# Embedding look-ups, pairwise bilinear field interactions and a three-layer network

A Trainium2 kernel in raw Bass, and a series of changes to it. Each change is traced through the code, then its result is given.

The batch is cut into four blocks of 256, and 32 field embeddings are handled as 16 tiles of two fields, which gives 64 look-ups. Pool gathers most look-ups into the rings `nat` and `nat01` and the tensor engine transposes them into `rows` by way of `t_ps`, while three early look-ups are made by one-hot products. A Python `Plan`, built before the kernel, fixes one order of 248 pieces (doubles and passes) that the tensor, vector and scalar queues all follow, with transposes, quads and folds attached to pieces. The tensor engine multiplies rows by pair kernels into `u_ps`, the vector engine multiplies by the partner rows, and the products are summed either by `add_up` matmuls into `z_ps` or by scalar-engine accumulation into `z_nat`. Semaphores count look-ups, pieces, products, quads and evacuations, and a three-layer network over `zT` ends the kernel.

## The inputs

The reference program's inputs, by name, type and shape:

~~~text
dense_ctx: float32 [1024, 16]
ids: int32 [1024, 32]
tbl_0: float32 [1250, 64]
tbl_1: float32 [12500, 64]
tbl_2: float32 [12500, 64]
tbl_3: float32 [1250, 64]
tbl_4: float32 [125000, 64]
tbl_5: float32 [1250, 64]
tbl_6: float32 [1000, 64]
tbl_7: float32 [12500, 64]
tbl_8: float32 [12500, 64]
tbl_9: float32 [1250, 64]
tbl_10: float32 [12500, 64]
tbl_11: float32 [1250, 64]
tbl_12: float32 [125000, 64]
tbl_13: float32 [125000, 64]
tbl_14: float32 [1000, 64]
tbl_15: float32 [1000, 64]
tbl_16: float32 [12500, 64]
tbl_17: float32 [1000, 64]
tbl_18: float32 [12500, 64]
tbl_19: float32 [1000, 64]
tbl_20: float32 [12500, 64]
tbl_21: float32 [1000, 64]
tbl_22: float32 [1250, 64]
tbl_23: float32 [1000, 64]
tbl_24: float32 [1250, 64]
tbl_25: float32 [1250, 64]
tbl_26: float32 [1000, 64]
tbl_27: float32 [1000, 64]
tbl_28: float32 [1250, 64]
tbl_29: float32 [1000, 64]
tbl_30: float32 [1000, 64]
tbl_31: float32 [1000, 64]
W_top1: float32 [512, 512]
b_top1: float32 [512]
W_top2: float32 [512, 256]
b_top2: float32 [256]
W_top3: float32 [256, 1]
L0_rec_kernel: float32 [64, 496, 64]
~~~

## The kernel

This version passes the check below.

~~~python
import numpy as np
import concourse.bass as bass
from concourse import mybir
from contextlib import ExitStack
BATCH, FIELDS, EMBED, DENSE = 1024, 32, 64, 16
PAIRS = FIELDS * (FIELDS - 1) // 2
HID1, HID2 = 512, 256
P = 128
TILES = FIELDS // 2
SIZE = 256
BLOCKS = BATCH // SIZE
SUBS = SIZE // P
K_ORDER = []
for tile in range(TILES):
    K_ORDER += [((tile, s), (tile, s + 1)) for s in range(0, tile - 1, 2)]
    if tile % 4 == 3:
        K_ORDER.append(((tile - 2, tile - 3), (tile, tile - 1)))
    if tile % 8 == 7:
        K_ORDER.append((tile, None))
NK = len(K_ORDER)
IN_PASSES = [((tile, 0), (tile, 1)) for tile in range(2, TILES)]
DOUBLES = [double for double in K_ORDER if double not in IN_PASSES]
ND = len(DOUBLES)
QUADS = ND // 2
SLOTS = 16
ZGROUPS, ZROWS = 2, 4
NP = len(IN_PASSES) // 2 * SUBS
SUMS = 16
assert NK == 62 and ND == 48 and QUADS == 24 and NP == 14 and len(IN_PASSES) * 8 + DENSE == P
def k_of(d):
    return K_ORDER.index(DOUBLES[d])
def self_tile(tile, bank, half, side):
    return tile - 7 + 4 * side + 2 * bank + half
def z_row(d, bank, half, side):
    q, first = divmod(d, 2)
    column_tile = 32 * (2 * first + bank)
    return (side, column_tile + 2 * q + half) if q < SLOTS else (2, column_tile + 16 * side + 2 * (q - SLOTS) + half)
def pass_row(tile, bank, field):
    return 8 * (tile - 2) + 4 * bank + field
def tile_of(d):
    return DOUBLES[d][0] if DOUBLES[d][1] is None else DOUBLES[d][1][0]
def pass_of(j):
    return 2 + 2 * (j // SUBS), j % SUBS
URING, PRING, CRING, RING, LANES = 3, 8, 3, 8, 8
BURST = 4
def quads_behind(n):
    return range(max(0, n // 2 - 3), n // 2 - 1) if n % BURST == BURST - 1 else range(0)
LOOKED_UP = BLOCKS * TILES
SMALL, CHUNKS = 1000, 8
PART = SMALL // CHUNKS
BY_VECTOR = 6
BY_SCALAR = CHUNKS - BY_VECTOR
SPLIT = ((0, 112), (112, PART))
FIELD_AT = list(range(FIELDS))
for here, there in ((4, 14), (5, 15), (7, 17), (8, 19), (9, 21)):
    FIELD_AT[here], FIELD_AT[there] = there, here
FRONT = (2, 3, 0, 1, 4)
BY_PRODUCT = tuple(m for m, tile in enumerate(FRONT) if tile >= 2)
PRODUCTS, FIRST_SMALL = len(BY_PRODUCT), 4
def tile_at(m):
    b, tile = divmod(m, TILES)
    return b, FRONT[tile] if b == 0 and tile < len(FRONT) else tile
IN_Z_PS = BY_PRODUCT[1:]
def copied_first(m):
    return max([n + 1 for n in range(m) if (n in IN_Z_PS) == (m in IN_Z_PS)], default=0) if m < len(FRONT) else m
def rows_needed(b, tile):
    return b * TILES + max(FRONT.index(t) if b == 0 and t in FRONT else t for t in range(tile + 1)) + 1
def lane_count(m):
    return 32 * SUBS * (m // LANES + (m % LANES not in BY_PRODUCT))
AHEAD = 30
def pieces_in_front(m):
    return max(0, (4 * m - AHEAD) * (ND + NP) // (4 * TILES))
K_FIRST = [min(d for d, double in enumerate(K_ORDER) if (double[1] or double)[0] == tile) for tile in range(2, TILES)] + [NK]
K_AFTER_TILE = [max(0, tile - 3) for tile in range(2, TILES)]
START, GATHER, LANDING = 3.2, 1.25, 2.35
PIECE, QUAD, TURN, TRANSPOSE, COPY, FOLD, FILL, PRODUCT, COMPARE = 0.87, 0.87, 0.17, 0.33, 0.55, 0.5, 0.23, 3.5, 3.8
class Plan:
    def __init__(self):
        self.order, self.before, self.behind, self.quads, self.sums, self.folded = [], [], [], [], [], []
        self.fill = [0] * LOOKED_UP
        self.now, self.copied, self.issued, self.there, self.done, self.here = 5.6, 0, START, [], [], []
        self.open, self.passes, self.summed, self.folds, self.doubles, self.through, self.marks = [], 0, [], 0, 0, [0], [(0, 0, 0)]
        while self.doubles < BLOCKS * ND:
            self.step()
        while self.open:
            self.add_sums(SUMS, 0)
    def landed(self, m):
        while len(self.there) <= m:
            n = len(self.there)
            if n in BY_PRODUCT:
                self.there.append(6.0 + COMPARE * (tile_at(n)[1] - 1) - PRODUCT)
                continue
            self.issued = max(self.issued, self.done[n - RING] if n >= RING else 0, self.through[pieces_in_front(n)]) + 2 * SUBS * GATHER
            self.there.append(self.issued - GATHER + LANDING)
        return self.there[m]
    def count(self):
        m = len(self.done)
        return 2 if m >= TILES and m % 2 == 0 else 1
    def next_there(self):
        return self.landed(len(self.done) + self.count() - 1)
    def left(self):
        n = self.doubles
        while n < BLOCKS * ND and rows_needed(n // ND, tile_of(n % ND)) <= len(self.done):
            n += 1
        return n - self.doubles
    def pass_there(self):
        b, j = divmod(self.passes, NP)
        return b < BLOCKS and len(self.open) < CRING and rows_needed(b, pass_of(j)[0] + 1) <= len(self.done)
    def transpose(self, into):
        m, count = len(self.done), self.count()
        if self.next_there() > self.now:
            if m < len(FRONT) and m not in BY_PRODUCT:
                self.fill[m] = int(0.8 * (self.next_there() - self.now) / FILL)
            self.now = self.next_there()
        into.append((m, count))
        if m in BY_PRODUCT:
            self.now = max(self.now + PRODUCT, 6.0 + COMPARE * (tile_at(m)[1] - 1))
        else:
            self.now += TURN + TRANSPOSE * count
        self.done += [self.now] * count
        self.copied = self.now + COPY
    def step(self):
        left, more = self.left(), len(self.done) < LOOKED_UP
        if more and (left == 0 or left == 1 and len(self.done) < TILES):
            if self.next_there() > self.now and self.pass_there():
                self.add_pass()
                return
            self.transpose(self.here)
            if left == 0:
                if self.left() and self.pass_there():
                    self.add_pass()
                if len(self.done) < TILES or not self.left():
                    return
        self.add_double()
    def append(self, what):
        self.order.append(what)
        self.before.append(self.here)
        self.here = []
        self.behind.append([])
        self.quads.append(range(0))
        self.sums.append([])
        self.folded.append(None)
        self.now += PIECE
        self.through.append(self.now + PIECE)
        self.mark()
        self.add_sums(6 if len(self.open) == CRING or self.doubles >= (BLOCKS - 1) * ND else 4, 2)
    def mark(self, quads=0):
        self.marks.append((self.now, len(self.order), quads or self.marks[-1][2]))
    def in_front(self, m, part):
        first, last = (next(mark[0] for mark in self.marks if mark[1] == n * (ND + NP)) for n in (1, BLOCKS))
        due = first + (last - first) / (4 * (LOOKED_UP - TILES)) * (4 * (m - TILES) - AHEAD + part)
        return max(mark for mark in self.marks if mark[0] <= max(0, due))
    def add_double(self):
        n = self.doubles
        b, d = divmod(n, ND)
        if self.left() and rows_needed(b, tile_of(d)) == len(self.done):
            self.now = max(self.now, self.copied)
        self.append((b, d, None))
        self.doubles += 1
        if n % BURST == BURST - 1:
            if self.pass_there():
                self.add_pass()
            if self.pass_there() and len(self.open) < 2:
                self.add_pass()
            if len(self.done) < LOOKED_UP and self.next_there() <= self.now - 1.5:
                self.transpose(self.behind[-1])
            self.quads[-1] = quads_behind(n)
            self.now += TURN
            for quad in self.quads[-1]:
                self.now += QUAD
                self.mark(quad + 1)
            self.now += TURN
            if self.summed and len(self.order) > self.summed[0] + 3:
                self.summed.pop(0)
                self.folded[-1] = self.folds
                self.folds += 1
                self.now += FOLD
    def add_pass(self):
        b, j = divmod(self.passes, NP)
        self.append((b, None, j))
        self.open.append([len(self.order) - 1, b, j, 0])
        self.passes += 1
    def add_sums(self, count, distance):
        while count > 0 and self.open and self.open[0][0] <= len(self.order) - 1 - distance:
            n, b, j, first = self.open[0]
            end = min(SUMS, first + count)
            count -= end - first
            self.sums[-1].append((b, j, first, end))
            self.open[0][3] = end
            if end == SUMS:
                self.open.pop(0)
                if j == NP - 1:
                    self.summed.append(len(self.order))
PLAN = Plan()
AT = {what: n for n, what in enumerate(PLAN.order)}
PIECES = len(PLAN.order)
SELFS = [(b, d) for b, d, _ in PLAN.order if d is not None and DOUBLES[d][1] is None]
assert PIECES == len(AT) == BLOCKS * (ND + NP) and PLAN.folds == BLOCKS
def tower(nc, ids, first_ids, tables, kern, dense, w1, b1, w2, b2, w3, out):
    f32, f32r, u32 = mybir.dt.float32, mybir.dt.float32r, mybir.dt.uint32
    ALU, ACT = mybir.AluOpType, mybir.ActivationFunctionType
    with ExitStack() as ctx:
        def sb(name, shape, dt=f32):
            return ctx.enter_context(nc.sbuf_tensor(name, shape, dt))
        def pb(name, shape):
            return ctx.enter_context(nc.psum_tensor(name, shape, f32))
        def sem(name):
            return ctx.enter_context(nc.semaphore(name))
        k_sb = sb("k_sb", [P, NK, 2, P])
        rows = sb("rows", [P, TILES, BATCH])
        nat = sb("nat", [P, RING, SUBS, P])
        nat01 = sb("nat01", [P, 2, SUBS, 2, P])
        prod = sb("prod", [P, PRING, 2, 2, SIZE])
        with nc.sbuf_tensor("id_row", [1, 2 * SIZE * PRODUCTS], f32r) as id_row, nc.sbuf_tensor("one_row", [1, PART], f32r) as one_row:
            pass
        pass_prod = sb("pass_prod", [P, CRING, 2, 2, SIZE])
        z_nat = sb("z_nat", [P, 2, SUBS, P])
        zT = sb("zT", [P, ZROWS, BATCH])
        by_self = sb("by_self", [P, 2, 2, SIZE])
        w3_sb = sb("w3_sb", [P, HID2 // P])
        b1_sb = sb("b1_sb", [P, HID1 // P])
        b2_sb = sb("b2_sb", [P, HID2 // P])
        y_sb = sb("y_sb", [P, BATCH // 4])
        ids_sb = sb("ids_sb", [P, BATCH // P * FIELDS], u32)
        ident = sb("ident", [P, P])
        row_number = sb("row_number", [P, CHUNKS])
        sel = sb("sel", [P, 62])
        w1_sb, w2_sb = rows[:, :, 0:P], rows[:, 0:HID1 * HID2 // P // P, P:2 * P]
        def cols_of(b):
            return slice(b * SIZE, (b + 1) * SIZE)
        k_flat = k_sb.rearrange("p d s n -> p (d s n)")
        small = [rows[0:PART, n, 2 * SIZE:] for n in range(4)]
        ones = [rows[0:PART, 4 + n, 2 * SIZE:] for n in range(12)] + [zT[0:PART, n, 2 * SIZE:] for n in range(4)]
        for t in range(2, PRODUCTS):
            spare = k_flat[0:PART, (NK - 20 * (t - 1)) * 2 * P:(NK - 20 * (t - 2)) * 2 * P].rearrange("p (x n) -> p x n", n=2 * SIZE)
            small += [spare[:, CHUNKS + h] for h in range(2)]
            ones += [spare[:, c] for c in range(CHUNKS)]
        small = [table.rearrange("p (c n) -> p c n", c=CHUNKS) for table in small]
        one_line = prod.rearrange("p r b s n -> p (r b s n)")[0:1]
        small_ids = one_line[:, 0:2 * SIZE * PRODUCTS].bitcast(u32)
        id_numbers = prod.rearrange("p r b s n -> p (r b s n)")[0:PART, 20 * SIZE:20 * SIZE + 2 * SIZE * PRODUCTS].rearrange("p (t n) -> p t n", t=PRODUCTS)
        one_line = one_line[:, 8 * SIZE:8 * SIZE + PART]
        def h1T(g, cols):
            return k_flat[:, g * BATCH + cols.start:g * BATCH + cols.stop]
        def h2T(g, cols):
            return k_flat[:, (4 + g) * BATCH + cols.start:(4 + g) * BATCH + cols.stop]
        u_ps = pb("u_ps", [P, URING, 2, 2, SIZE])
        t_ps = pb("t_ps", [P, 2, SUBS, P])
        z_ps = pb("z_ps", [P, 2, SIZE])
        id_ps = [u_ps[0:PART, URING - 1, n].rearrange("p h n -> p (h n)") for n in range(2)]
        u_flat = u_ps.rearrange("p r h s n -> p (r h) (s n)")
        def h_ps(n):
            return u_flat[:, n % 6, :]
        ids_in, ident_zero, ident_ready = sem("ids_in"), sem("ident_zero"), sem("ident_ready")
        row_number_ready, ones_ready = sem("row_number_ready"), sem("ones_ready")
        distance_ready, ones_by_act = sem("distance_ready"), sem("ones_by_act")
        small_ids_in, small_table_in = sem("small_ids_in"), [sem(f"small_table_in{t}") for t in range(PRODUCTS)]
        one_line_ready, one_row_ready, ids_copied, id_row_ready, ids_spread = sem("one_line_ready"), sem("one_row_ready"), sem("ids_copied"), sem("id_row_ready"), sem("ids_spread")
        sel_zero, sel_ready = sem("sel_zero"), sem("sel_ready")
        gathered = [sem(f"gathered{s}") for s in range(LANES)]
        transposed, rows_ready, by_self_in = sem("transposed"), sem("rows_ready"), sem("by_self_in")
        k_in = [sem(f"k_in{n}") for n in range(TILES)]
        u_ready, prod_ready, summed, z_out = sem("u_ready"), sem("prod_ready"), sem("summed"), sem("z_out")
        z_zero, pass_summed, z_transposed, zT_out = sem("z_zero"), sem("pass_summed"), sem("z_transposed"), sem("zT_out")
        dense_in = [sem(f"dense_in{b}") for b in range(BLOCKS)]
        w1_in, w2_in, small_in = sem("w1_in"), sem("w2_in"), sem("small_in")
        h1_ps_ready, h1_ready, h2_ps_ready, h2_ready = sem("h1_ps_ready"), sem("h1_ready"), sem("h2_ps_ready"), sem("h2_ready")
        y_ps_ready, y_ready, stored = sem("y_ps_ready"), sem("y_ready"), sem("stored")
        def nat_of(m, s):
            b, tile = tile_at(m)
            return nat01[:, b % 2, s, tile, :] if tile < 2 else nat[:, m % RING, s, :]
        block_done = [max(AT[b, ND - 1, None], AT[b, None, NP - 1]) + 1 for b in range(BLOCKS)]
        block = ctx.enter_context(nc.Block())
        @block.gpsimd
        def _(pool):
            nc.gpsimd.memset(ident[:], 0.0).then_inc(ident_zero, 1)
            pool.wait_ge(ident_zero, 1)
            nc.gpsimd.affine_select(out=ident[:], in_=ident[:], compare_op=ALU.not_equal, fill=1.0, base=0,
                                    pattern=[[-1, P]], channel_multiplier=1).then_inc(ident_ready, 1)
            nc.gpsimd.iota(row_number[:], [[1, CHUNKS]], base=0, channel_multiplier=CHUNKS,
                           allow_small_or_imprecise_dtypes=True).then_inc(row_number_ready, 1)
            pool.wait_ge(ids_in, 16)
            for m in range(LOOKED_UP):
                if m in BY_PRODUCT:
                    continue
                b, tile = tile_at(m)
                if m >= LANES:
                    pool.wait_ge(transposed, m - LANES + 1)
                if tile == 0 and b >= 2:
                    pool.wait_ge(prod_ready, AT[b - 2, None, NP - 1] + 1)
                for n in range(SUBS):
                    for h in range(2):
                        _, pieces, quads = PLAN.in_front(m, 2 * n + h)
                        if pieces:
                            pool.wait_ge(u_ready, pieces)
                        if quads:
                            pool.wait_ge(summed, quads)
                        f = 2 * tile + h
                        col = (b * SUBS + n) * FIELDS + f
                        pool.indirect_dma_start(
                            nat_of(m, n)[:, h * EMBED:(h + 1) * EMBED], None, tables[f],
                            bass.IndirectOffsetOnAxis(ids_sb[:, col:col + 1], 0)).then_inc(gathered[m % LANES], 16)
            for m in range(LOOKED_UP - LANES, LOOKED_UP):
                pool.wait_ge(gathered[m % LANES], lane_count(m))
        @block.sync
        def _(sp):
            sp.dma_start(ids_sb[:], ids).then_inc(ids_in, 16)
            sp.dma_start(small_ids, first_ids).then_inc(small_ids_in, 16)
            def small_load(t):
                for h in range(2):
                    table = tables[FIRST_SMALL + 2 * t + h].rearrange("(p c) n -> p c n", c=CHUNKS)
                    for first, end in SPLIT:
                        sp.dma_start(small[2 * t + h][first:end], table[first:end]).then_inc(small_table_in[t], 16)
            for t in range(PRODUCTS):
                small_load(t)
            def by_self_load(n):
                b, d = SELFS[n]
                tile = DOUBLES[d][0]
                sp.wait_ge(rows_ready, b * TILES + tile + 1)
                if n > 0:
                    sp.wait_ge(prod_ready, AT[SELFS[n - 1] + (None,)] + 1)
                for bank in range(2):
                    for half in range(2):
                        t = self_tile(tile, bank, half, 0)
                        sp.dma_start(by_self[EMBED * half:EMBED * (half + 1), :, bank, :],
                                     rows[EMBED * (1 - bank):EMBED * (2 - bank), t:t + 5:4, cols_of(b)]).then_inc(by_self_in, 16)
            def dense_load(b):
                sp.dma_start(z_nat[:, b % 2, :, P - DENSE:P], dense[:, b * SUBS:(b + 1) * SUBS, :]).then_inc(dense_in[b], 16)
            for n, (first, end) in enumerate(zip(K_FIRST, K_FIRST[1:])):
                if K_AFTER_TILE[n] == 8:
                    by_self_load(0)
                if n == 0:
                    sp.wait_ge(gathered[FRONT.index(0)], lane_count(FRONT.index(0)))
                if K_AFTER_TILE[n]:
                    sp.wait_ge(transposed, K_AFTER_TILE[n])
                sp.dma_start(k_sb[:, first:end], kern[:, first:end]).then_inc(k_in[n + 2], 16)
            sp.dma_start(w3_sb[:], w3).then_inc(small_in, 16)
            sp.dma_start(b1_sb[:], b1).then_inc(small_in, 16)
            sp.dma_start(b2_sb[:], b2).then_inc(small_in, 16)
            sp.wait_ge(z_zero, 1)
            dense_load(0)
            dense_load(1)
            by_self_load(1)
            sp.wait_ge(prod_ready, block_done[0])
            sp.dma_start(w1_sb, w1).then_inc(w1_in, 16)
            sp.dma_start(w2_sb, w2).then_inc(w2_in, 16)
            for b in range(1, BLOCKS):
                by_self_load(2 * b)
                if b + 1 < BLOCKS:
                    sp.wait_ge(z_transposed, b)
                    dense_load(b + 1)
                by_self_load(2 * b + 1)
            sp.wait_ge(y_ready, 1)
            sp.dma_start(out.rearrange("o (k n) -> (o k) n", k=4), y_sb[0:P:32, :]).then_inc(stored, 16)
            sp.wait_ge(stored, 16)
        @block.scalar
        def _(act):
            def rows_out(m, count):
                b, tile = tile_at(m)
                act.wait_ge(transposed, m + count)
                if m in IN_Z_PS:
                    nc.scalar.activation(rows[:, tile, cols_of(b)], z_ps[:, 0], ACT.Copy).then_inc(rows_ready, 1)
                else:
                    nc.scalar.activation(rows[:, tile:tile + count, cols_of(b)],
                                         t_ps[:, 0:count].rearrange("p t n c -> p t (n c)"), ACT.Copy).then_inc(rows_ready, count)
            def add_along(b, j, first, end):
                tile, s = pass_of(j)
                if first == 0:
                    act.wait_ge(prod_ready, AT[b, None, j] + 1)
                for x in range(first, end):
                    bank, t, field = x // 8, x // 4 % 2, x % 4
                    row = pass_row(tile + t, bank, field)
                    of = pass_prod[:, (b * NP + j) % CRING, bank, t, field * EMBED:(field + 1) * EMBED]
                    op = nc.scalar.activation(of, of, ACT.Copy, accum_out=z_nat[:, b % 2, s, row:row + 1])
                if end == SUMS:
                    op.then_inc(pass_summed, 1)
            def z_evacuate(b, g):
                act.wait_ge(summed, b * QUADS + min(QUADS, (g + 1) * SLOTS))
                if g == 0:
                    nc.scalar.activation(zT[:, 0:2, cols_of(b)], z_ps[:], ACT.Copy).then_inc(z_out, 1)
                else:
                    nc.scalar.activation(zT[:, 2, cols_of(b)], z_ps[:, 0, :], ACT.Copy).then_inc(z_out, 1)
            def zT_evacuate(b):
                act.wait_ge(z_transposed, b + 1)
                nc.scalar.activation(zT[:, ZROWS - 1, cols_of(b)], t_ps[:, 0].rearrange("p n c -> p (n c)"), ACT.Copy).then_inc(zT_out, 1)
            act.wait_ge(ident_ready, 1)
            nc.scalar.activation(y_sb[:, 0:1], ident[:, 0:1], ACT.Copy)
            for t in range(PRODUCTS):
                act.wait_ge(ids_spread, t + 1)
                nc.scalar.activation(id_numbers[:, t], id_ps[t % 2], ACT.Copy).then_inc(ids_copied, 1)
            def make_ones(t):
                for c in range(BY_VECTOR, CHUNKS):
                    nc.scalar.activation(ones[t * CHUNKS + c], id_numbers[:, t], ACT.Abs, scale=-1.0, bias=row_number[0:PART, c:c + 1]).then_inc(distance_ready, 1)
                for c in range(BY_VECTOR, CHUNKS):
                    act.wait_ge(distance_ready, t * BY_SCALAR + c - BY_VECTOR + 1)
                    nc.scalar.activation(ones[t * CHUNKS + c], ones[t * CHUNKS + c], ACT.Relu, scale=-1.0, bias=1.0).then_inc(ones_by_act, 1)
            act.wait_ge(row_number_ready, 1)
            act.wait_ge(ids_copied, PRODUCTS)
            for t in range(2):
                make_ones(t)
            for n, (b, d, j) in enumerate(PLAN.order):
                for m, count in PLAN.before[n]:
                    if m == len(FRONT):
                        act.wait_ge(z_zero, 1)
                    rows_out(m, count)
                    if m in BY_PRODUCT[:-2]:
                        make_ones(BY_PRODUCT.index(m) + 2)
                for which in PLAN.sums[n]:
                    add_along(*which)
                for m, count in PLAN.behind[n]:
                    rows_out(m, count)
                for q in PLAN.quads[n]:
                    if q % QUADS in (SLOTS - 1, QUADS - 1):
                        z_evacuate(q // QUADS, q % QUADS // SLOTS)
                if PLAN.folded[n] is not None:
                    zT_evacuate(PLAN.folded[n])
            z_evacuate(BLOCKS - 1, ZGROUPS - 1)
            act.wait_ge(small_in, 48)
            def h1_out(n):
                m, cols = n % 4, slice(n // 4 * 512, (n // 4 + 1) * 512)
                act.wait_ge(h1_ps_ready, n + 1)
                nc.scalar.activation(h1T(m, cols), h_ps(n), ACT.Relu, bias=b1_sb[:, m:m + 1]).then_inc(h1_ready, 1)
            for n in range(8):
                h1_out(n)
            for n in range(4):
                m, cols = n % 2, slice(n // 2 * 512, (n // 2 + 1) * 512)
                act.wait_ge(h2_ps_ready, n + 1)
                nc.scalar.activation(h2T(m, cols), h_ps(8 + n), ACT.Relu, bias=b2_sb[:, m:m + 1]).then_inc(h2_ready, 1)
            act.wait_ge(y_ps_ready, 1)
            nc.scalar.activation(y_sb[0:97, :], h_ps(12)[0:97, 0:(BATCH // 4)], ACT.Copy).then_inc(y_ready, 1)
        @block.vector
        def _(dve):
            nc.vector.memset(one_line, 1.0).then_inc(one_line_ready, 1)
            nc.vector.memset(sel[:], 0.0).then_inc(sel_zero, 1)
            nc.vector.memset(z_nat[:], 0.0).then_inc(z_zero, 1)
            dve.wait_ge(one_line_ready, 1)
            nc.vector.tensor_copy(one_row[:], one_line).then_inc(one_row_ready, 1)
            dve.wait_ge(sel_zero, 1)
            nc.vector.memset(sel[0:EMBED, 30:31], 1.0).then_inc(sel_ready, 1)
            nc.vector.memset(sel[EMBED:P, 31:32], 1.0).then_inc(sel_ready, 1)
            dve.wait_ge(small_ids_in, 16)
            for t in range(PRODUCTS):
                part = slice(2 * SIZE * t, 2 * SIZE * (t + 1))
                nc.vector.tensor_copy(id_row[:, part], small_ids[:, part]).then_inc(id_row_ready, 1)
            dve.wait_ge(row_number_ready, 1)
            for n in range(PRODUCTS * CHUNKS):
                t, c = divmod(n, CHUNKS)
                if c >= BY_VECTOR:
                    continue
                dve.wait_ge(ids_copied, t + 1)
                for h in range(2):
                    half = slice(SIZE * h, SIZE * (h + 1))
                    nc.vector.tensor_scalar(ones[n][:, half], id_numbers[:, t, half], row_number[0:PART, c:c + 1], None, ALU.is_equal).then_inc(ones_ready, 1)
            def multiply_double(n, b, d):
                u, a = u_ps[:, n % URING], b * ND + d
                to = prod[:, a % PRING]
                dve.wait_ge(u_ready, n + 1)
                if a >= PRING:
                    dve.wait_ge(summed, (a - PRING) // 2 + 1)
                one, two = DOUBLES[d]
                if two is not None:
                    by = rows[:, one[1]:two[1] + 1:two[1] - one[1], cols_of(b)]
                    nc.vector.tensor_tensor(to, u, by.unsqueeze(1).to_broadcast([P, 2, 2, SIZE]), ALU.mult).then_inc(prod_ready, 1)
                else:
                    dve.wait_ge(by_self_in, 64 * (SELFS.index((b, d)) + 1))
                    nc.vector.tensor_tensor(to, u, by_self.rearrange("p s b n -> p b s n"), ALU.mult).then_inc(prod_ready, 1)
            def multiply_pass(n, b, j):
                u, k = u_ps[:, n % URING], b * NP + j
                dve.wait_ge(u_ready, n + 1)
                if k >= CRING:
                    dve.wait_ge(pass_summed, k - CRING + 1)
                by = nat01[:, b % 2, pass_of(j)[1]].rearrange("p t n -> p (t n)").unsqueeze(1).unsqueeze(1)
                nc.vector.tensor_tensor(pass_prod[:, k % CRING], u, by.to_broadcast([P, 2, 2, SIZE]), ALU.mult).then_inc(prod_ready, 1)
            for n, (b, d, j) in enumerate(PLAN.order):
                if d is not None:
                    multiply_double(n, b, d)
                else:
                    multiply_pass(n, b, j)
        @block.tensor
        def _(pe):
            def fill(n, count):
                if count and n >= URING:
                    pe.wait_ge(prod_ready, n - URING + 1)
                for _ in range(count):
                    nc.tensor.matmul(u_ps[:, n % URING, 0, 0, 0:P], ident[:], ident[:], start=True, stop=True)
            def transpose(m, count, folds):
                for t in range(m, m + count):
                    pe.wait_ge(gathered[t % LANES], lane_count(t))
                pe.wait_ge(rows_ready, copied_first(m))
                if folds:
                    pe.wait_ge(zT_out, folds)
                for t in range(count):
                    for s in range(SUBS):
                        op = nc.tensor.transpose(t_ps[:, t, s, :], nat_of(m + t, s), ident[:])
                op.then_inc(transposed, count)
            def spread_ids(t):
                pe.wait_ge(id_row_ready, t + 1)
                if t >= 2:
                    pe.wait_ge(ids_copied, t - 1)
                nc.tensor.matmul(id_ps[t % 2], one_row[:], id_row[:, 2 * SIZE * t:2 * SIZE * (t + 1)], start=True, stop=True).then_inc(ids_spread, 1)
            def look_up(m):
                t = tile_at(m)[1] - 2
                place = z_ps[:, 0] if m in IN_Z_PS else t_ps[:, 0].rearrange("p s n -> p (s n)")
                pe.wait_ge(small_table_in[t], 16 * len(SPLIT) * 2)
                if copied_first(m):
                    pe.wait_ge(rows_ready, copied_first(m))
                for c in range(CHUNKS):
                    for h in range(2):
                        if c < BY_VECTOR:
                            pe.wait_ge(ones_ready, 2 * (t * BY_VECTOR + c) + h + 1)
                        else:
                            pe.wait_ge(ones_by_act, t * BY_SCALAR + c - BY_VECTOR + 1)
                        op = nc.tensor.matmul(place[EMBED * h:EMBED * (h + 1)], small[2 * t + h][:, c],
                                              ones[t * CHUNKS + c][:, SIZE * h:SIZE * (h + 1)], start=c == 0, stop=c == CHUNKS - 1)
                op.then_inc(transposed, 1)
            def fold(b, tiles):
                pe.wait_ge(pass_summed, (b + 1) * NP)
                pe.wait_ge(dense_in[b], 16)
                pe.wait_ge(rows_ready, tiles)
                if b > 0:
                    pe.wait_ge(zT_out, b)
                for s in range(SUBS):
                    op = nc.tensor.transpose(t_ps[:, 0, s, :], z_nat[:, b % 2, s, :], ident[:])
                op.then_inc(z_transposed, 1)
            def interact(n, b, d):
                if n >= URING:
                    pe.wait_ge(prod_ready, n - URING + 1)
                pe.wait_ge(rows_ready, rows_needed(b, tile_of(d)))
                for side in range(2):
                    u = u_ps[:, n % URING, :, side, :]
                    if DOUBLES[d][1] is not None:
                        tile = DOUBLES[d][side][0]
                        for h in range(2):
                            part = slice(EMBED * h, EMBED * (h + 1))
                            op = nc.tensor.matmul(u[:, h, :], k_sb[part, k_of(d), side, :], rows[part, tile, cols_of(b)], start=True, stop=True)
                    else:
                        for turn in range(2):
                            for h in range(2):
                                half = turn ^ h
                                tile = self_tile(DOUBLES[d][0], h, half, side)
                                part, into = slice(EMBED * h, EMBED * (h + 1)), slice(EMBED * half, EMBED * (half + 1))
                                op = nc.tensor.matmul(u[into, h, :], k_sb[part, k_of(d), side, into],
                                                      rows[part, tile, cols_of(b)], start=True, stop=True)
                op.then_inc(u_ready, 1)
            def interact_pass(n, b, j):
                first, s = pass_of(j)
                at = b * SIZE + s * P
                if n >= URING:
                    pe.wait_ge(prod_ready, n - URING + 1)
                pe.wait_ge(rows_ready, rows_needed(b, first + 1))
                for t in range(2):
                    k = K_ORDER.index(((first + t, 0), (first + t, 1)))
                    for h in range(2):
                        part = slice(EMBED * h, EMBED * (h + 1))
                        op = nc.tensor.matmul(u_ps[:, n % URING, h, t, :], rows[part, first + t, at:at + P],
                                              k_sb[part, k].rearrange("p s n -> p (s n)"), start=True, stop=True)
                op.then_inc(u_ready, 1)
            def add_up(quad):
                b, q = divmod(quad, QUADS)
                g, slot = divmod(q, SLOTS)
                if slot == 0 and (b, g) != (0, 0):
                    pe.wait_ge(z_out, b * ZGROUPS + g)
                pe.wait_ge(prod_ready, AT[b, 2 * q + 1, None] + 1)
                a, last = 2 * quad, slot == SLOTS - 1 or q == QUADS - 1
                if g == 0:
                    for k in range(4):
                        op = nc.tensor.matmul(z_ps[32 * k:32 * k + 32, :, :], sel[:, 30 - 2 * slot:62 - 2 * slot],
                                              prod[:, (a + k // 2) % PRING, k % 2], start=slot == 0, stop=last)
                else:
                    for side in range(2):
                        row = 16 * side + 2 * slot
                        for k in range(4):
                            op = nc.tensor.matmul(z_ps[32 * k:32 * k + 32, 0, :], sel[:, 30 - row:62 - row],
                                                  prod[:, (a + k // 2) % PRING, k % 2, side], start=slot == side == 0, stop=last and side == 1)
                op.then_inc(summed, 1)
            pe.wait_ge(ident_ready, 1)
            pe.wait_ge(one_row_ready, 1)
            fill(0, 4)
            for t in range(PRODUCTS):
                spread_ids(t)
            pe.wait_ge(sel_ready, 2)
            k_here, tiles, folds = 1, 0, 0
            for n, (b, d, j) in enumerate(PLAN.order):
                for m, count in PLAN.before[n]:
                    fill(n, PLAN.fill[m])
                    if m in BY_PRODUCT:
                        look_up(m)
                    else:
                        transpose(m, count, folds)
                    tiles += count
                needed = tile_of(d) if d is not None else pass_of(j)[0] + 1
                while k_here < needed:
                    k_here += 1
                    pe.wait_ge(k_in[k_here], 16)
                if d is not None:
                    interact(n, b, d)
                else:
                    interact_pass(n, b, j)
                for m, count in PLAN.behind[n]:
                    transpose(m, count, folds)
                    tiles += count
                for quad in PLAN.quads[n]:
                    add_up(quad)
                if PLAN.folded[n] is not None:
                    fold(PLAN.folded[n], tiles)
                    folds += 1
            for quad in range(BLOCKS * QUADS - BURST // 2, BLOCKS * QUADS):
                add_up(quad)
            def h1_product(n):
                m, cols = n % 4, slice(n // 4 * 512, (n // 4 + 1) * 512)
                for r in range(ZROWS):
                    op = nc.tensor.matmul(h_ps(n), w1_sb[:, r * (HID1 // P) + m, :], zT[:, r, cols], start=r == 0, stop=r == ZROWS - 1)
                op.then_inc(h1_ps_ready, 1)
            pe.wait_ge(w1_in, 16)
            pe.wait_ge(z_out, (BLOCKS - 2) * ZGROUPS)
            pe.wait_ge(zT_out, BLOCKS - 2)
            pe.wait_ge(prod_ready, PIECES)
            for n in range(4):
                h1_product(n)
            pe.wait_ge(z_out, BLOCKS * ZGROUPS)
            pe.wait_ge(zT_out, BLOCKS)
            for n in range(4, 8):
                if n >= 6:
                    pe.wait_ge(h1_ready, n - 5)
                h1_product(n)
            pe.wait_ge(w2_in, 16)
            for n in range(4):
                m, cols = n % 2, slice(n // 2 * 512, (n // 2 + 1) * 512)
                pe.wait_ge(h1_ready, max(4 * (n // 2 + 1), n + 3))
                for g in range(HID1 // P):
                    op = nc.tensor.matmul(h_ps(8 + n), w2_sb[:, g * (HID2 // P) + m, :], h1T(g, cols), start=g == 0, stop=g == HID1 // P - 1)
                op.then_inc(h2_ps_ready, 1)
            pe.wait_ge(small_in, 48)
            for g in range(HID2 // P):
                for k in range(4):
                    if k % 2 == 0:
                        pe.wait_ge(h2_ready, k + g + 1)
                    op = nc.tensor.matmul(h_ps(12)[32 * k:32 * k + 1, 0:(BATCH // 4)], w3_sb[:, g:g + 1], h2T(g, slice(k * (BATCH // 4), (k + 1) * (BATCH // 4))),
                                          start=g == 0, stop=g == HID2 // P - 1)
            op.then_inc(y_ps_ready, 1)
def kernel(**inputs):
    import concourse.bacc as bacc
    from concourse.bass_utils import run_bass_kernel_spmd
    nc = bacc.Bacc("TRN2", target_bir_lowering=False, num_devices=1)
    arrays = {}
    def dram(name, a):
        a = np.ascontiguousarray(a)
        arrays[name] = a
        return nc.dram_tensor(name, a.shape, mybir.dt.from_np(a.dtype), kind="ExternalInput").ap()
    k_in = np.asarray(inputs["L0_rec_kernel"])
    w1_in = np.asarray(inputs["W_top1"])
    first = [r * (2 * FIELDS - r - 1) // 2 - r - 1 for r in range(FIELDS)]
    k_rows = np.zeros((2, EMBED, NK, 2, 2, EMBED), k_in.dtype)
    w1_rows = np.zeros((ZROWS, P, HID1), w1_in.dtype)
    for k, double in enumerate(K_ORDER):
        for side in range(2):
            for bank in range(2):
                for half in range(2):
                    if double[1] is not None:
                        tile, s = double[side]
                        moves, other = FIELD_AT[2 * tile + bank], FIELD_AT[2 * s + half]
                    else:
                        t = self_tile(double[0], bank, half, side)
                        moves, other = FIELD_AT[2 * t + bank], FIELD_AT[2 * t + 1 - bank]
                    pair = first[min(moves, other)] + max(moves, other)
                    k_rows[bank, :, k, side, half] = k_in[:, pair] if moves > other else k_in[:, pair].T
                    if double in DOUBLES:
                        w1_rows[z_row(DOUBLES.index(double), bank, half, side)] = w1_in[pair]
                    else:
                        w1_rows[ZROWS - 1, pass_row(tile, bank, 2 * s + half)] = w1_in[pair]
    w1_rows[ZROWS - 1, P - DENSE:P] = w1_in[PAIRS:]
    ids = np.asarray(inputs["ids"])[:, FIELD_AT]
    first_ids = ids[0:SIZE, FIRST_SMALL:FIRST_SMALL + 2 * PRODUCTS].T.reshape(1, -1).view(np.uint32)
    ids = ids.reshape(BATCH // P, P, FIELDS).transpose(1, 0, 2).reshape(P, -1).view(np.uint32)
    args = [dram("ids", ids), dram("first_ids", first_ids), [dram(f"tbl_{f}", np.asarray(inputs[f"tbl_{f}"])) for f in FIELD_AT],
            dram("kern", k_rows.reshape(P, NK, 2, P)), dram("dense", np.asarray(inputs["dense_ctx"]).reshape(BATCH // P, P, DENSE).transpose(1, 0, 2)),
            dram("w1", w1_rows.transpose(1, 0, 2).reshape(P, -1, P)), dram("b1", np.asarray(inputs["b_top1"]).reshape(-1, P).T),
            dram("w2", np.asarray(inputs["W_top2"]).reshape(-1, P, HID2).transpose(1, 0, 2).reshape(P, -1, P)),
            dram("b2", np.asarray(inputs["b_top2"]).reshape(-1, P).T),
            dram("w3", np.asarray(inputs["W_top3"]).reshape(-1, P).T)]
    out = nc.dram_tensor("out", (1, BATCH), mybir.dt.float32, kind="ExternalOutput").ap()
    tower(nc, *args, out)
    r = run_bass_kernel_spmd(nc, [arrays], core_ids=[0])
    return r.results[0]["out"].reshape(BATCH, 1)
~~~

## The check

Each version is built for the chip and then run in the instruction-level simulator with its race detector on. The run must end, and the outputs must be finite and agree with the reference within bounds. A version can fail by a data race (a PSUM bank conflict among them), a semaphore race, a deadlock, NaN or inf, wrong values, a read of memory that it has not written, or a refusal by the build. The simulator fills memory that was never written with NaN and refuses most reads of bytes that still belong to an earlier tile.

## Change 1, to the kernel above

~~~diff
--- before.py
+++ after.py
@@ -68,6 +68,7 @@
 def lane_count(m):
     return 32 * SUBS * (m // LANES + (m % LANES not in BY_PRODUCT))
 AHEAD = 30
+UNPACED, RUNS_FROM, FIRST_BURST, RUNS, PAUSE = 12, 16, 3, (0, 3, 5, 8, 10, 13), 4
 def pieces_in_front(m):
     return max(0, (4 * m - AHEAD) * (ND + NP) // (4 * TILES))
 K_FIRST = [min(d for d, double in enumerate(K_ORDER) if (double[1] or double)[0] == tile) for tile in range(2, TILES)] + [NK]
@@ -194,6 +195,7 @@
 PLAN = Plan()
 AT = {what: n for n, what in enumerate(PLAN.order)}
 PIECES = len(PLAN.order)
+LAST_PIECE = [n for n, quads in enumerate(PLAN.quads) if len(quads)]
 SELFS = [(b, d) for b, d, _ in PLAN.order if d is not None and DOUBLES[d][1] is None]
 assert PIECES == len(AT) == BLOCKS * (ND + NP) and PLAN.folds == BLOCKS
 def tower(nc, ids, first_ids, tables, kern, dense, w1, b1, w2, b2, w3, out):
@@ -225,6 +227,7 @@
         ident = sb("ident", [P, P])
         row_number = sb("row_number", [P, CHUNKS])
         sel = sb("sel", [P, 62])
+        zeros = sb("zeros", [P, P])
         w1_sb, w2_sb = rows[:, :, 0:P], rows[:, 0:HID1 * HID2 // P // P, P:2 * P]
         def cols_of(b):
             return slice(b * SIZE, (b + 1) * SIZE)
@@ -251,6 +254,7 @@
         u_flat = u_ps.rearrange("p r h s n -> p (r h) (s n)")
         def h_ps(n):
             return u_flat[:, n % 6, :]
+        zeros_there = sem("zeros_there")
         ids_in, ident_zero, ident_ready = sem("ids_in"), sem("ident_zero"), sem("ident_ready")
         row_number_ready, ones_ready = sem("row_number_ready"), sem("ones_ready")
         distance_ready, ones_by_act = sem("distance_ready"), sem("ones_by_act")
@@ -280,6 +284,7 @@
             nc.gpsimd.iota(row_number[:], [[1, CHUNKS]], base=0, channel_multiplier=CHUNKS,
                            allow_small_or_imprecise_dtypes=True).then_inc(row_number_ready, 1)
             pool.wait_ge(ids_in, 16)
+            pauses = 0
             for m in range(LOOKED_UP):
                 if m in BY_PRODUCT:
                     continue
@@ -291,10 +296,19 @@
                 for n in range(SUBS):
                     for h in range(2):
                         _, pieces, quads = PLAN.in_front(m, 2 * n + h)
-                        if pieces:
+                        if pieces and m < UNPACED:
                             pool.wait_ge(u_ready, pieces)
-                        if quads:
+                        if quads and m < UNPACED:
                             pool.wait_ge(summed, quads)
+                        if m >= RUNS_FROM:
+                            of_three, place = divmod(4 * (m - RUNS_FROM) + 2 * n + h, 16)
+                            if place in RUNS:
+                                for _ in range(PAUSE):
+                                    pauses += 1
+                                    nc.gpsimd.memset(zeros[:], 0.0).then_inc(zeros_there, 1)
+                                    pool.wait_ge(zeros_there, pauses)
+                                if RUNS.index(place) % 2 == 0:
+                                    pool.wait_ge(u_ready, LAST_PIECE[FIRST_BURST + 3 * of_three + RUNS.index(place) // 2] - 1)
                         f = 2 * tile + h
                         col = (b * SUBS + n) * FIELDS + f
                         pool.indirect_dma_start(
~~~

From look-up 12 the gathers lose their planned `u_ready` and `summed` waits, and from 16 they go in runs set by `zeros` memsets and `LAST_PIECE` waits. Two things are to be checked: whether `nat` and `nat01` slots are still rewritten only after their last readers, and whether each `u_ready` wait names pieces the tensor queue issues without the gathers held behind it.

`nat` has eight slots, read only by PE's `transpose`. `pool.wait_ge(transposed, m - LANES + 1)` still precedes every gather from look-up 8, so look-up m - 8 has been read. `multiply_pass` also reads `nat01`; tile 0 of blocks 2 and 3 still waits for `AT[b - 2, None, NP - 1] + 1`, and tile 1 follows on the same queue. Both rings hold.

`LAST_PIECE[k]` ends the burst of double 4k + 7. For each o, the waits inside look-ups 16 + 4o and 17 + 4o ask at most 24 + 12o doubles, and the one inside 18 + 4o asks 28 + 12o. `landed` indexes `self.through[pieces_in_front(n)]`, so the first pair's transpose stands behind at least 36 + 15.5o pieces. Its rows allow at most 14 + 3.5o passes, leaving 22 + 12o doubles, and a burst end makes that 24 + 12o.

The second pair has 44 + 15.5o pieces less at most 15.5 + 3.5o passes, hence 28 + 12o doubles. A transpose placed at `left == 0` comes later; the tightest case is 57 doubles against 48. No awaited piece stands behind a held transpose.

Verdict: it passes the check.

Result: the version passed the check.

## Change 2, to the kernel above

~~~diff
--- before.py
+++ after.py
@@ -68,6 +68,7 @@
 def lane_count(m):
     return 32 * SUBS * (m // LANES + (m % LANES not in BY_PRODUCT))
 AHEAD = 30
+SPACED = 12
 def pieces_in_front(m):
     return max(0, (4 * m - AHEAD) * (ND + NP) // (4 * TILES))
 K_FIRST = [min(d for d, double in enumerate(K_ORDER) if (double[1] or double)[0] == tile) for tile in range(2, TILES)] + [NK]
@@ -225,6 +226,7 @@
         ident = sb("ident", [P, P])
         row_number = sb("row_number", [P, CHUNKS])
         sel = sb("sel", [P, 62])
+        zeros = sb("zeros", [P, P])
         w1_sb, w2_sb = rows[:, :, 0:P], rows[:, 0:HID1 * HID2 // P // P, P:2 * P]
         def cols_of(b):
             return slice(b * SIZE, (b + 1) * SIZE)
@@ -251,6 +253,7 @@
         u_flat = u_ps.rearrange("p r h s n -> p (r h) (s n)")
         def h_ps(n):
             return u_flat[:, n % 6, :]
+        zeros_there = sem("zeros_there")
         ids_in, ident_zero, ident_ready = sem("ids_in"), sem("ident_zero"), sem("ident_ready")
         row_number_ready, ones_ready = sem("row_number_ready"), sem("ones_ready")
         distance_ready, ones_by_act = sem("distance_ready"), sem("ones_by_act")
@@ -290,11 +293,15 @@
                     pool.wait_ge(prod_ready, AT[b - 2, None, NP - 1] + 1)
                 for n in range(SUBS):
                     for h in range(2):
-                        _, pieces, quads = PLAN.in_front(m, 2 * n + h)
-                        if pieces:
-                            pool.wait_ge(u_ready, pieces)
-                        if quads:
-                            pool.wait_ge(summed, quads)
+                        if m < SPACED:
+                            _, pieces, quads = PLAN.in_front(m, 2 * n + h)
+                            if pieces:
+                                pool.wait_ge(u_ready, pieces)
+                            if quads:
+                                pool.wait_ge(summed, quads)
+                        else:
+                            nc.gpsimd.memset(zeros[:], 0.0).then_inc(zeros_there, 1)
+                            pool.wait_ge(zeros_there, 4 * (m - SPACED) + 2 * n + h + 1)
                         f = 2 * tile + h
                         col = (b * SUBS + n) * FIELDS + f
                         pool.indirect_dma_start(
~~~

From look-up 12 on, a memset of `zeros` and a wait on `zeros_there` stand before each gather in place of the planned `u_ready` and `summed` waits. Two things are to be checked: whether the `transposed` and `prod_ready` waits alone keep gathers off `nat` and `nat01` slots still being read, and whether each `zeros_there` wait value equals the number of memsets issued so far.

Look-up m writes `nat[:, m % RING]`, eight slots whose only reader is `nc.tensor.transpose`. In front of its gathers stands `pool.wait_ge(transposed, m - LANES + 1)`, and `transposed` is posted on the last transpose of a group, so the slot's previous rows have been read. `nat01` has a second reader, `multiply_pass`. Tile 0 of blocks 2 and 3 waits for `prod_ready` to reach `AT[b - 2, None, NP - 1] + 1`, the last pass of the block that used the same half, and tile 1 comes later on the same queue. The removed `u_ready` and `summed` waits ordered no buffer, and taking waits away closes no circle.

Look-ups 12 to 63 hold none of `BY_PRODUCT`, which is (0, 1, 4), so no iteration is skipped. The value `4 * (m - SPACED) + 2 * n + h + 1` starts at 1 and rises by one for each gather up to 208, and one memset with an increment of 1 stands before each wait. The wait also orders each write of `zeros` after the one before it.

Verdict: it passes the check.

Result: the version passed the check.

## Change 3, to the kernel above

~~~diff
--- before.py
+++ after.py
@@ -68,6 +68,7 @@
 def lane_count(m):
     return 32 * SUBS * (m // LANES + (m % LANES not in BY_PRODUCT))
 AHEAD = 30
+SPACED = 12
 def pieces_in_front(m):
     return max(0, (4 * m - AHEAD) * (ND + NP) // (4 * TILES))
 K_FIRST = [min(d for d, double in enumerate(K_ORDER) if (double[1] or double)[0] == tile) for tile in range(2, TILES)] + [NK]
@@ -225,6 +226,7 @@
         ident = sb("ident", [P, P])
         row_number = sb("row_number", [P, CHUNKS])
         sel = sb("sel", [P, 62])
+        zeros = sb("zeros", [P, P])
         w1_sb, w2_sb = rows[:, :, 0:P], rows[:, 0:HID1 * HID2 // P // P, P:2 * P]
         def cols_of(b):
             return slice(b * SIZE, (b + 1) * SIZE)
@@ -251,6 +253,7 @@
         u_flat = u_ps.rearrange("p r h s n -> p (r h) (s n)")
         def h_ps(n):
             return u_flat[:, n % 6, :]
+        zeros_there = sem("zeros_there")
         ids_in, ident_zero, ident_ready = sem("ids_in"), sem("ident_zero"), sem("ident_ready")
         row_number_ready, ones_ready = sem("row_number_ready"), sem("ones_ready")
         distance_ready, ones_by_act = sem("distance_ready"), sem("ones_by_act")
@@ -295,6 +298,10 @@
                             pool.wait_ge(u_ready, pieces)
                         if quads:
                             pool.wait_ge(summed, quads)
+                        if m >= SPACED and h == 0:
+                            for turn in range(2):
+                                nc.gpsimd.memset(zeros[:], 0.0).then_inc(zeros_there, 1)
+                                pool.wait_ge(zeros_there, 4 * (m - SPACED) + 2 * n + turn + 1)
                         f = 2 * tile + h
                         col = (b * SUBS + n) * FIELDS + f
                         pool.indirect_dma_start(
~~~

From look-up 12 on, two memsets of `zeros`, each with a wait on `zeros_there`, are placed before each pair of gathers, and the planned waits stay. Two things are to be checked: whether `4 * (m - SPACED) + 2 * n + turn + 1` equals the memsets issued by then, and whether `zeros` fits in SBUF beside the existing tensors without sharing bytes with any in use.

Two memsets run for each pair (m, n) from look-up 12 on, because `h == 0` admits one of the two values of `h`. Look-ups 12 to 63 hold none of `BY_PRODUCT`, so nothing is skipped. The value `4 * (m - SPACED) + 2 * n + turn + 1` gives 1, 2 for n = 0, then 3, 4 for n = 1, and 5 at the next look-up, up to 208. Each memset adds 1 and is waited for before the next, so the count matches and every write of `zeros` is ordered after the last. A memset waits on nothing of another engine, so the planned waits gain no new dependency.

Per partition, `k_sb` takes 63,488 bytes, `rows` 65,536, `prod` 32,768, `zT` 16,384, `pass_prod` 12,288 and the rest 21,304, in all 211,768. `zeros` adds 512, giving 212,280. The Trainium skill's SBUF page leaves about 208 KiB, 212,992 bytes, on trn2. Only `id_row` and `one_row` are given back, before `pass_prod` is allocated; the other tensors stay in `ctx` to the end, so `zeros` has bytes of its own.

Verdict: it passes the check.

Result: the version passed the check.

## Change 4, on top of change 2

~~~diff
--- before.py
+++ after.py
@@ -68,7 +68,7 @@
 def lane_count(m):
     return 32 * SUBS * (m // LANES + (m % LANES not in BY_PRODUCT))
 AHEAD = 30
-SPACED = 12
+RUNS_FROM, FIRST_BURST, IN_RUN, PER_BURST, PAUSE = 14, 2, 3, 5, 4
 def pieces_in_front(m):
     return max(0, (4 * m - AHEAD) * (ND + NP) // (4 * TILES))
 K_FIRST = [min(d for d, double in enumerate(K_ORDER) if (double[1] or double)[0] == tile) for tile in range(2, TILES)] + [NK]
@@ -195,6 +195,12 @@
 PLAN = Plan()
 AT = {what: n for n, what in enumerate(PLAN.order)}
 PIECES = len(PLAN.order)
+LAST_PIECE = [n for n, (_, d, _) in enumerate(PLAN.order) if len(PLAN.quads[n])]
+def run_of(m, part):
+    if m < RUNS_FROM:
+        return None, None
+    burst, place = divmod(4 * (m - RUNS_FROM) + part, PER_BURST)
+    return FIRST_BURST + burst, place
 SELFS = [(b, d) for b, d, _ in PLAN.order if d is not None and DOUBLES[d][1] is None]
 assert PIECES == len(AT) == BLOCKS * (ND + NP) and PLAN.folds == BLOCKS
 def tower(nc, ids, first_ids, tables, kern, dense, w1, b1, w2, b2, w3, out):
@@ -283,6 +289,7 @@
             nc.gpsimd.iota(row_number[:], [[1, CHUNKS]], base=0, channel_multiplier=CHUNKS,
                            allow_small_or_imprecise_dtypes=True).then_inc(row_number_ready, 1)
             pool.wait_ge(ids_in, 16)
+            pauses = 0
             for m in range(LOOKED_UP):
                 if m in BY_PRODUCT:
                     continue
@@ -293,15 +300,20 @@
                     pool.wait_ge(prod_ready, AT[b - 2, None, NP - 1] + 1)
                 for n in range(SUBS):
                     for h in range(2):
-                        if m < SPACED:
+                        burst, place = run_of(m, 2 * n + h)
+                        if burst is None:
                             _, pieces, quads = PLAN.in_front(m, 2 * n + h)
                             if pieces:
                                 pool.wait_ge(u_ready, pieces)
                             if quads:
                                 pool.wait_ge(summed, quads)
-                        else:
-                            nc.gpsimd.memset(zeros[:], 0.0).then_inc(zeros_there, 1)
-                            pool.wait_ge(zeros_there, 4 * (m - SPACED) + 2 * n + h + 1)
+                        elif place in (0, IN_RUN):
+                            for _ in range(PAUSE):
+                                pauses += 1
+                                nc.gpsimd.memset(zeros[:], 0.0).then_inc(zeros_there, 1)
+                                pool.wait_ge(zeros_there, pauses)
+                            if place == 0:
+                                pool.wait_ge(u_ready, LAST_PIECE[burst] - 1)
                         f = 2 * tile + h
                         col = (b * SUBS + n) * FIELDS + f
                         pool.indirect_dma_start(
~~~

The one-memset spacing becomes runs from look-up 14, with four-memset pauses and a `u_ready` wait from `LAST_PIECE` at the head of each group of five gathers. Two things are to be checked: whether the tensor queue reaches `LAST_PIECE[burst] - 1` pieces without a transpose of rows gathered after that wait, and whether `nat` and `nat01` slots are rewritten only after their last readers.

`run_of` starts a group at every fifth gather from look-up 14, and `LAST_PIECE[k]` ends the burst that closes double 4k + 7. Twelve bursts carry 60 gathers where a block needs 64, so the held gather slips one look-up per block. The second gather of look-up 55 has number 4 * 41 + 1 = 165 = 5 * 33: place 0, burst 35, closing double 147.

Double 147 is `d` = 3 of block 3, in tile 6, and needs look-up 54, which the plan transposes together with 55. With 54 rows done, doubles up to 146 are used up; `step` puts that transpose in `self.here`, then a pass, double 147 and the burst's pass. `LAST_PIECE[35] - 1` therefore still counts the first pass, behind the transpose on PE's queue.

PE waits on `gathered[7]` for all four gathers of look-up 55, with one posted. Pool holds the other three at `u_ready`, whose next increment is that pass's last matmul, queued behind PE's wait. The circle is closed. The `transposed` and `prod_ready` waits stand unchanged, so the `nat` and `nat01` slots are safe.

Verdict: it deadlocks.

Result: the version deadlocked.

~~~text
DeadlockException: Deadlock detected!
simulate(): machine quiescent with 5 timeline(s) still parked — deadlock:
  Core 0: PE waits for PL, PL waits for PE.
  Core 0: PE is stuck at I-5573 (EventSemaphore, just before kernel.py:513): gathered7 (Sem126) is 400 and must be >= 448. PL I-1347 (DMACopy, kernel.py:319) would add 16, but comes 1 instruction after I-1346, where PL is stuck; 6 more instructions would add to it.
  Core 0: PL is stuck at I-1346 (RegisterMove, just before kernel.py:319): u_ready (Sem146) is 192 and must be >= 193. PE I-5583 (Matmult, kernel.py:574) would add 1, but comes 9 instructions after I-5573, where PE is stuck; 55 more instructions would add to it.
[cut]
~~~

## Change 5, to the kernel above

This one passes the check and is taken as given; a later change starts from it.

~~~diff
--- before.py
+++ after.py
@@ -42,9 +42,9 @@
 def pass_of(j):
     return 2 + 2 * (j // SUBS), j % SUBS
 URING, PRING, CRING, RING, LANES = 3, 8, 3, 8, 8
-BURST = 4
+BURST = 2
 def quads_behind(n):
-    return range(max(0, n // 2 - 3), n // 2 - 1) if n % BURST == BURST - 1 else range(0)
+    return range(max(0, n // 2 - 2), n // 2 - 1) if n % BURST == BURST - 1 else range(0)
 LOOKED_UP = BLOCKS * TILES
 SMALL, CHUNKS = 1000, 8
 PART = SMALL // CHUNKS
@@ -68,6 +68,7 @@
 def lane_count(m):
     return 32 * SUBS * (m // LANES + (m % LANES not in BY_PRODUCT))
 AHEAD = 30
+IN_STEP = {5: 4}
 def pieces_in_front(m):
     return max(0, (4 * m - AHEAD) * (ND + NP) // (4 * TILES))
 K_FIRST = [min(d for d, double in enumerate(K_ORDER) if (double[1] or double)[0] == tile) for tile in range(2, TILES)] + [NK]
@@ -284,7 +285,9 @@
                 if m in BY_PRODUCT:
                     continue
                 b, tile = tile_at(m)
-                if m >= LANES:
+                if m in IN_STEP:
+                    pool.wait_ge(transposed, IN_STEP[m])
+                elif m >= LANES:
                     pool.wait_ge(transposed, m - LANES + 1)
                 if tile == 0 and b >= 2:
                     pool.wait_ge(prod_ready, AT[b - 2, None, NP - 1] + 1)
@@ -604,7 +607,7 @@
                 if PLAN.folded[n] is not None:
                     fold(PLAN.folded[n], tiles)
                     folds += 1
-            for quad in range(BLOCKS * QUADS - BURST // 2, BLOCKS * QUADS):
+            for quad in range(BLOCKS * QUADS - 2, BLOCKS * QUADS):
                 add_up(quad)
             def h1_product(n):
                 m, cols = n % 4, slice(n // 4 * 512, (n // 4 + 1) * 512)
~~~

## Change 6, on top of change 5

This one passes the check and is taken as given; a later change starts from it.

~~~diff
--- before.py
+++ after.py
@@ -159,9 +159,7 @@
         self.append((b, d, None))
         self.doubles += 1
         if n % BURST == BURST - 1:
-            if self.pass_there():
-                self.add_pass()
-            if self.pass_there() and len(self.open) < 2:
+            if self.pass_there() and (n % 4 == 3 or len(self.open) < 2):
                 self.add_pass()
             if len(self.done) < LOOKED_UP and self.next_there() <= self.now - 1.5:
                 self.transpose(self.behind[-1])
@@ -285,9 +283,7 @@
                 if m in BY_PRODUCT:
                     continue
                 b, tile = tile_at(m)
-                if m in IN_STEP:
-                    pool.wait_ge(transposed, IN_STEP[m])
-                elif m >= LANES:
+                if m >= LANES:
                     pool.wait_ge(transposed, m - LANES + 1)
                 if tile == 0 and b >= 2:
                     pool.wait_ge(prod_ready, AT[b - 2, None, NP - 1] + 1)
~~~

## Change 7, on top of change 6

~~~diff
--- before.py
+++ after.py
@@ -283,7 +283,9 @@
                 if m in BY_PRODUCT:
                     continue
                 b, tile = tile_at(m)
-                if m >= LANES:
+                if m in IN_STEP:
+                    pool.wait_ge(transposed, IN_STEP[m])
+                elif m >= LANES:
                     pool.wait_ge(transposed, m - LANES + 1)
                 if tile == 0 and b >= 2:
                     pool.wait_ge(prod_ready, AT[b - 2, None, NP - 1] + 1)
@@ -603,7 +605,7 @@
                 if PLAN.folded[n] is not None:
                     fold(PLAN.folded[n], tiles)
                     folds += 1
-            for quad in range(BLOCKS * QUADS - 2, BLOCKS * QUADS):
+            for quad in range(BLOCKS * QUADS - BURST // 2, BLOCKS * QUADS):
                 add_up(quad)
             def h1_product(n):
                 m, cols = n % 4, slice(n // 4 * 512, (n // 4 + 1) * 512)
~~~

The `IN_STEP` wait before look-up 5 returns, and the closing `add_up` loop starts at `BLOCKS * QUADS - BURST // 2` instead of two quads from the end. Two things are to be checked: whether `transposed` can reach 4 before look-up 5 is gathered, and whether the closing loop issues every quad that `quads_behind` leaves, so that `summed` reaches `BLOCKS * QUADS`.

`pool.wait_ge(transposed, IN_STEP[m])` asks for 4 in front of look-up 5. Look-ups 0 and 1 come from `look_up`, 2 and 3 are gathered earlier on Pool's queue, and 4 is a product that Pool skips. All four steps needed stand in `PLAN.before[0]`, ahead of any piece, so the count arrives without look-up 5.

`BURST` is 2, and `quads_behind(n)` yields `range(n // 2 - 2, n // 2 - 1)` at odd n from 5 on: quad 0 at n = 5 and quad 93 at n = 191. The closing loop is now `range(96 - 1, 96)`, quad 95 alone. Quad 94 has no issuer, so `add_up` posts `summed` 94 + 1 = 95 times.

ACT's last `z_evacuate(BLOCKS - 1, ZGROUPS - 1)` waits for 3 * 24 + 24 = 96 and parks. It would post the eighth `z_out`. PE finishes `add_up`, computes four `h1_product` calls and stops at `pe.wait_ge(z_out, BLOCKS * ZGROUPS)`, which asks 8 with 7 posted. PE holds no further `summed` increment, ACT cannot move, `y_ready` never comes and SP waits for it without end.

Verdict: it deadlocks.

Result: the version deadlocked.

~~~text
DeadlockException: Deadlock detected!
simulate(): machine quiescent with 6 timeline(s) still parked — deadlock:
  Core 0: ACT is stuck at I-2492 (Activation, kernel.py:383): summed (Sem147) is 95 and must be >= 96. Everything found on this core that adds to it has run; PE I-5846 (Matmult, kernel.py:574) is the last in program order.
  Core 0: DVE is stuck at I-5931 (EventSemaphore, just after kernel.py:467): barrier_Pool_Activation_PE_DVE_SP_release (Sem97) is 0 and must be >= 1. PL I-5936 (EventSemaphore) would add 4, but comes 1 instruction after I-5935, where PL is stuck.
  Core 0: SP is stuck at I-1404 (DMACopy, kernel.py:355): y_ready (Sem165) is 0 and must be >= 1. ACT I-2519 (Activation, kernel.py:431) would add 1, but comes 14 instructions after I-2492, where ACT is stuck.
[cut]
~~~

## Change 8, to the kernel above

~~~diff
--- before.py
+++ after.py
@@ -42,9 +42,9 @@
 def pass_of(j):
     return 2 + 2 * (j // SUBS), j % SUBS
 URING, PRING, CRING, RING, LANES = 3, 8, 3, 8, 8
-BURST = 4
+BURST = 2
 def quads_behind(n):
-    return range(max(0, n // 2 - 3), n // 2 - 1) if n % BURST == BURST - 1 else range(0)
+    return range(max(0, n // 2 - 2), n // 2 - 1) if n % BURST == BURST - 1 else range(0)
 LOOKED_UP = BLOCKS * TILES
 SMALL, CHUNKS = 1000, 8
 PART = SMALL // CHUNKS
~~~

`BURST` goes from 4 to 2 and `quads_behind` yields a range one quad long, while the closing `add_up` loop keeps its `BURST // 2` expression. Two things are to be checked: whether `quads_behind` and that closing loop together issue every quad, so that the last `z_evacuate` sees its `summed` count, and whether the rebuilt `PLAN` satisfies its asserts without circular `PLAN.in_front` waits.

`quads_behind` now gives one quad at each odd n from 5, since n = 1 and n = 3 yield empty ranges: quad (n - 5) / 2, from 0 at n = 5 to 93 at n = 191. Quads 94 and 95 are left to the tail. There `range(BLOCKS * QUADS - BURST // 2, BLOCKS * QUADS)` is `range(95, 96)`, because `BURST // 2` fell from 2 to 1. Quad 94, the doubles 44 and 45 of block 3, is never added, and `summed` ends at 95.

ACT closes its piece loop with `z_evacuate(BLOCKS - 1, ZGROUPS - 1)`, whose wait is 3 * QUADS + 24 = 96. No later `add_up` exists, so ACT stays there and `z_out` stays at 3 * 2 + 1 = 7. PE goes on to `pe.wait_ge(z_out, BLOCKS * ZGROUPS)`, asking 8, and parks; the rest of ACT's queue, `y_ready` among it, is behind the same wait, and SP's store waits for `y_ready`.

The asserts on `PLAN` count pieces and folds and never quads, so the build passes them. Marks take their quads from `PLAN.quads`, so no `in_front` wait asks for the missing one.

Verdict: it deadlocks.

Result: the version deadlocked.

~~~text
DeadlockException: Deadlock detected!
simulate(): machine quiescent with 6 timeline(s) still parked — deadlock:
  Core 0: ACT is stuck at I-2491 (Activation, kernel.py:382): summed (Sem147) is 95 and must be >= 96. Everything found on this core that adds to it has run; PE I-5846 (Matmult, kernel.py:573) is the last in program order.
  Core 0: PE is stuck at I-5868 (EventSemaphore, just before kernel.py:612): z_out (Sem148) is 7 and must be >= 8. ACT I-2491 (Activation, kernel.py:382) would add 1, but ACT is stuck at it.
  Core 0: SP is stuck at I-1403 (DMACopy, kernel.py:354): y_ready (Sem165) is 0 and must be >= 1. ACT I-2518 (Activation, kernel.py:430) would add 1, but comes 14 instructions after I-2491, where ACT is stuck.
[cut]
~~~
